# A change to a kernel

A Trainium2 kernel in raw Bass. Each change is traced through the code before it is run; then its result is given, and at the end why.

## The inputs

From the reference program:

~~~python
kernel_name = 'mk_conv_preact_d2_conv_nhwc512_r2_5e03ec'
_drawn_inputs = setup_inputs
def setup_inputs(seed: int=0):
    np.random.seed(seed)
    _w = jnp.asarray
    def _rec_inputs():
        import jax
        import jax.numpy as jnp
        _gk = jax.random.key(seed)
        x = -0.0003929 + 0.9999 * jax.random.normal(jax.random.fold_in(_gk, 1), (8, 32, 32, 256), jnp.float32)
        return x
    x = _rec_inputs()
    def _L0_conv_setup():
        import jax, jax.numpy as jnp
        import numpy as np
        DIM = 256
        NUM_HEADS = 8
        B, NW, W = (8, 32, 32)
        key = jax.random.key(seed)
        k1, k2, k3 = jax.random.split(key, 3)
        x = jax.random.normal(k1, (B, NW, W, DIM), dtype=jnp.float32)
        w_qkv = jax.random.normal(k2, (DIM, 3 * DIM), dtype=jnp.float32) * DIM ** (-0.5)
        w_proj = jax.random.normal(k3, (DIM, DIM), dtype=jnp.float32) * DIM ** (-0.5)
        b_proj = jnp.zeros((DIM,), dtype=jnp.float32)
        return {'x': x, 'w_qkv': w_qkv, 'w_proj': w_proj, 'b_proj': b_proj}
    _L0_conv_all = _L0_conv_setup()
    _L0_conv_in = {k: v for k, v in _L0_conv_all.items() if k in ('w_qkv', 'w_proj', 'b_proj')}
    del _L0_conv_all
    def _L1_conv_setup():
        import jax, jax.numpy as jnp
        import numpy as np
        key = jax.random.key(seed)
        k1, k2, k3, k4, k5 = jax.random.split(key, 5)
        B, H, W, C = (4, 32, 32, 256)
        ratio = 8
        d = C // ratio
        x = jax.random.normal(k1, (B, H, W, C), dtype=jnp.float32)
        Wq = jax.random.normal(k2, (C, d), dtype=jnp.float32) * np.sqrt(2.0 / C)
        Wk = jax.random.normal(k3, (C, d), dtype=jnp.float32) * np.sqrt(2.0 / C)
        Wv = jax.random.normal(k4, (C, C), dtype=jnp.float32) * np.sqrt(2.0 / C)
        gamma = jax.random.normal(k5, (1,), dtype=jnp.float32)
        return {'x': x, 'Wq': Wq, 'Wk': Wk, 'Wv': Wv, 'gamma': gamma}
    _L1_conv_all = _L1_conv_setup()
    _L1_conv_in = {k: v for k, v in _L1_conv_all.items() if k in ('Wq', 'Wk', 'Wv', 'gamma')}
    del _L1_conv_all
    return {'x': x, 'L0_conv_w_qkv': _L0_conv_in['w_qkv'], 'L0_conv_w_proj': _L0_conv_in['w_proj'], 'L0_conv_b_proj': _L0_conv_in['b_proj'], 'L1_conv_Wq': _L1_conv_in['Wq'], 'L1_conv_Wk': _L1_conv_in['Wk'], 'L1_conv_Wv': _L1_conv_in['Wv'], 'L1_conv_gamma': _L1_conv_in['gamma']}
def setup_inputs(seed=0):
    import zlib
    import numpy as np
    out = dict(_drawn_inputs(seed))
    spreads = {'L0_conv_b_proj': (0.0, 0.1)}
    factors = {}
    for name, (base, spread) in spreads.items():
        noise = np.random.default_rng([zlib.crc32(name.encode()), seed]).standard_normal(out[name].shape)
        drawn = base * np.exp(spread * noise) if base else spread * noise
        out[name] = jnp.asarray(drawn.astype(out[name].dtype))
    for name, factor in factors.items():
        out[name] = (out[name] * factor).astype(out[name].dtype)
    return out
~~~

## The kernel

This version passes the check below. Parts that the changes do not touch are left out, as marked.

~~~python
import concourse.bass as bass
from concourse import mybir
from contextlib import ExitStack
F32 = mybir.dt.float32
F16 = mybir.dt.float16
ALU = mybir.AluOpType
ACT = mybir.ActivationFunctionType
X = mybir.AxisListType.X
P = 128
IMAGES, TOKENS, CH = 8, 1024, 256
TILES = TOKENS // P
CT = CH // P
CHUNK = 512
CHUNKS = TOKENS // CHUNK
TPC = CHUNK // P
HEADS, DH = 8, 32
WIN = 32
# ... lines 18 to 22 left out
def nth(b, per, n):
    return b * per + n
def build(nc, x, w_qkv, w_proj, b_proj, wq1, wk1, wv1, gamma, ident_d, group_d, masks_d, out):
    x_v = x.rearrange("b (t y) w c -> b t (y w) c", t=TILES)
    out_v = out.rearrange("b (t y) w c -> b t (y w) c", t=TILES)
    with ExitStack() as ctx:
        def sb(name, shape, dt=F32):
            return ctx.enter_context(nc.sbuf_tensor(name, shape, dt))
        def sem(name):
            return ctx.enter_context(nc.semaphore(name))
        ident = sb("ident", [P, P])
        group_avg = sb("group_avg", [P, P])
        masks = sb("masks", [P, 2])
# ... lines 36 to 39 left out
        wqk1_h, wqk1_l = sb("wqk1_h", [P, CT, P], F16), sb("wqk1_l", [P, CT, P], F16)
        wv1_h, wv1_l = sb("wv1_h", [P, CT, CH], F16), sb("wv1_l", [P, CT, CH], F16)
# ... lines 42 to 47 left out
        f_q = sb("f_q", [P, 1])
        f_proj = sb("f_proj", [P, 1])
        f_energy = sb("f_energy", [P, 1])
        f_out = sb("f_out", [P, 1])
        minus_half = sb("minus_half", [P, CT])
        xin = sb("xin", [P, TILES, CH])
# ... lines 54 to 67 stand in the diff
        b_nh, b_nl = sb("b_nh", [P, CT, TOKENS], F16), sb("b_nl", [P, CT, TOKENS], F16)
        b_xT = sb("b_xT", [P, CT, TOKENS])
        qk_h = sb("qk_h", [P, TOKENS], F16)
        qk_hl = sb("qk_hl", [P, TOKENS], F16)
        q_stack = sb("q_stack", [P, TOKENS], F16)
        k_stack = sb("k_stack", [P, TOKENS], F16)
        v_h, v_l = sb("v_h", [P, TILES, VCOL], F16), sb("v_l", [P, TILES, VCOL], F16)
        max_neg = sb("max_neg", [P, TILES])
        max_hl = sb("max_hl", [P, TILES, 2], F16)
        ident_h = sb("ident_h", [P, P], F16)
        e32 = sb("e32", [P, 2, TOKENS])
        e_h, e_l = sb("e_h", [P, TILES, TOKENS], F16), sb("e_l", [P, TILES, TOKENS], F16)
        y_inv = sb("y_inv", [P, TILES])
        y_fac = sb("y_fac", [P, TILES])
        norm = {k: dict(st=sb(k + "st", [P, CT, CHUNKS, 6]), mv=sb(k + "mv", [P, CT, 2]),
# ... lines 83 to 92 left out
        pa = ctx.enter_context(nc.psum_tensor("pa", [P, 4, CHUNK], F32))
        pb = ctx.enter_context(nc.psum_tensor("pb", [P, 4, CHUNK], F32))
# ... lines 95 to 105 left out
        s_pool = sem("s_pool")
        a_load = [sem(f"a_load{c}") for c in range(CHUNKS)]
        a_xb = sem("a_xb")
        a_x1 = sem("a_x1")
        a_s = sem("a_s")
        a_o = sem("a_o")
        a_y = sem("a_y")
        a_qk = sem("a_qk")
# ... lines 114 to 119 stand in the diff
        a_exp = sem("a_exp")
        a_sum = sem("a_sum")
# ... lines 122 to 127 stand in the diff
        b_copy = sem("b_copy")
        b_qk = sem("b_qk")
        b_qkh = sem("b_qkh")
        b_qkl = sem("b_qkl")
# ... lines 132 to 142 left out
        b_exp = sem("b_exp")
# ... lines 144 to 150 left out
        n_ = {k: {e: sem(f"{k}n_{e}") for e in (
# ... lines 152 to 162 left out
            "r",
            "nb",
            "xn",
# ... lines 166 to 173 stand in the diff
        def all_steps(eng, first, second):
            def peeled(half, i):
                half(i, *(0 <= n < IMAGES for n in (i, i - 1, i + 1, i + 2)))
# ... lines 177 to 179 left out
            with eng.Fori(2, IMAGES - 3) as i:
                first(i, True, True, True, True)
                second(i, True, True, True, True)
            for i in range(IMAGES - 3, IMAGES + 1):
# ... lines 184 to 190 left out
        def last_image(b):
            return isinstance(b, int) and b == IMAGES - 1
        def result_bank(b, it):
            if last_image(b):
                it = it % 6
# ... lines 196 to 204 stand in the diff
            eng.nop(nofuse=True)
            eng.dma_start(dst[2 * j:2 * j + 2].rearrange("t p c -> p t c"), y[:, 2 * j:2 * j + 2, :]).then_inc(b_out[j], 16)
        block = ctx.enter_context(nc.Block())
        @block.sync
        def _(sp):
            sp.dma_start(ident[:], ident_d).then_inc(s_const, 16)
            def load(b):
                for c in range(CHUNKS):
                    after(sp, n_["a"]["tr"], nth(b, 4, 0))
                    sp.nop(nofuse=True)
                    after(sp, a_xb, nth(b, 1, 0))
                    sp.nop(nofuse=True)
                    src = x_v[b] if isinstance(b, int) else x_v[bass.ds(b, 1)].rearrange("o t p c -> (o t) p c")
                    sp.dma_start(xin[:, c * TPC:(c + 1) * TPC, :],
                                 src[c * TPC:(c + 1) * TPC].rearrange("t p c -> p t c")).then_inc(a_load[c], 16)
            def b_stacks(b):
                sp.wait_ge(b_qkl, nth(b, 2, 2))
                sp.nop(nofuse=True)
                after(sp, b_st, nth(b, 8, 0))
                sp.nop(nofuse=True)
                sp.dma_start(q_stack[0:64, :], qk_hl[0:64, :]).then_inc(b_stack, 16)
                sp.dma_start(k_stack[32:96, :], qk_hl[64:128, :]).then_inc(b_stack, 16)
                sp.dma_start(q_stack[64:96, :], qk_hl[0:32, :]).then_inc(b_stack, 16)
                sp.dma_start(k_stack[0:32, :], qk_hl[64:96, :]).then_inc(b_stack, 16)
            def a_regroup(b):
                sp.wait_ge(a_ol, nth(b, 2, 2))
                sp.nop(nofuse=True)
                after(sp, a_y, nth(b, 4, 0))
# ... lines 233 to 250 stand in the diff
                sp.wait_ge(b_out[j], nth(IMAGES, 16, 0))
        @block.tensor
        def _(pe):
            def transposes(k, b, jobs):
                u = bufs[k]
                for j in jobs:
                    c, ct = divmod(j, CT)
                    if k == "a":
                        bank = j
                        pe.wait_ge(a_load[c], nth(b, 16, 16))
                        after(pe, a_sub, nth(b, 2, 0))
                    else:
                        bank = 2 + j % 2
                        pe.wait_ge(a_x1, nth(b, 4, 2 * (c + 1)))
                        if j < 2:
                            after(pe, b_vl, nth(b, 4, j - 1))
                        else:
                            pe.wait_ge(u["s_xt"], nth(b, 4, j - 1))
                    for t in range(TPC):
                        last = nc.tensor.transpose(u["ps"][:, bank, t * P:(t + 1) * P],
                                                   u["src"][:, c * TPC + t, ct * P:(ct + 1) * P], ident[:])
                    last.then_inc(u["s_tr"], 1)
# ... lines 273 to 280 stand in the diff
                pe.wait_ge(u["s_var"], nth(b, 1, 1))
                nc.tensor.matmul(pb[:, 3, u["col"]:u["col"] + CT], group_avg[:], u["e"][:], start=True, stop=True).then_inc(u["s_gv"], 1)
            def project_T(out_ap, wh, wl, cols, c, nh, nl):
                tok = slice(c * CHUNK, (c + 1) * CHUNK)
                for ct in range(CT):
                    last = split3(out_ap, (wh[:, ct, cols], wl[:, ct, cols]), (nh[:, ct, tok], nl[:, ct, tok]),
                                  start=(ct == 0), stop=(ct == CT - 1))
                return last
            def project(out_ap, lhs, wh, wl, cols):
                for ct in range(CT):
                    last = split3(out_ap, (lhs[0][:, ct], lhs[1][:, ct]), (wh[:, ct, cols], wl[:, ct, cols]),
                                  start=(ct == 0), stop=(ct == CT - 1))
                return last
            def a_project_qk(b, c, ds):
                for d in ds:
                    pe.wait_ge(n_["a"]["nl"], nth(b, 4, 2 * c + 2))
                    if c == 0:
                        after(pe, a_ol, nth(b, 2, 0))
                    elif d < 2:
                        pe.wait_ge(a_qe, nth(b, 4, d + 1))
                    elif isinstance(b, int) and b == 0:
                        pe.wait_ge(a_ke, nth(b, 4, d - 1))
                    else:
                        pe.wait_ge(a_x1, nth(b, 4, d - 3))
                    project_T(pa[:, d, :], wqkv_h, wqkv_l, slice(d * P, (d + 1) * P), c, a_nh, a_nl).then_inc(a_qk, 1)
            def a_project_v(b, js):
                for j in js:
                    if j < 2:
                        after(pe, b_exp, nth(b, 8, -8))
                    else:
                        pe.wait_ge(a_ve, nth(b, 4, j - 1))
                    for t in range(2):
                        tok = slice((2 * j + t) * P, (2 * j + t + 1) * P)
# ... lines 314 to 357 stand in the diff
                    pe.wait_ge(a_ox, nth(b, 256, 256))
                    if j >= 2:
                        pe.wait_ge(a_x1, nth(b, 4, j - 1))
                    elif b_next:
                        pe.wait_ge(a_ke, nth(b, 4, j + 5))
                    for t in range(2):
                        h = 2 * j + t
# ... lines 365 to 373 stand in the diff
                        pe.wait_ge(n_["a"]["ve"], nth(b, 1, 3))
                    if j < 2:
                        after(pe, b_y, nth(b, 8, j - 1))
                    else:
                        pe.wait_ge(b_vl, nth(b, 4, j - 1))
                    for t in range(2):
                        tok = slice((2 * j + t) * P, (2 * j + t + 1) * P)
                        last = project(pb[:, 2 + j % 2, t * CH:(t + 1) * CH], (b_nh[:, :, tok], b_nl[:, :, tok]), wv1_h, wv1_l, slice(0, CH))
# ... lines 382 to 391 stand in the diff
                    last = nc.tensor.matmul(pb[:, c, :], k_stack[0:96, it * P:(it + 1) * P],
                                            q_stack[0:96, c * CHUNK:(c + 1) * CHUNK], start=True, stop=True)
                last.then_inc(b_s, 1)
            def b_max_rows(b):
                pe.wait_ge(b_mxl, nth(b, 1, 1))
                for it in range(TILES):
                    last = nc.tensor.matmul(pb[96:98, it // TPC, (it % TPC) * P:(it % TPC + 1) * P],
                                            max_hl[:, it, :], ident_h[:], start=True, stop=True)
                last.then_inc(b_row, 1)
            def b_energy_T(b, jt):
                if jt == 0:
                    pe.wait_ge(b_rows, nth(b, 1, 1))
                else:
                    pe.wait_ge(b_exp, nth(b, 8, jt))
                for c in range(CHUNKS):
                    last = nc.tensor.matmul(pb[:, c, :], q_stack[0:98, jt * P:(jt + 1) * P],
                                            k_stack[0:98, c * CHUNK:(c + 1) * CHUNK], start=True, stop=True)
                last.then_inc(b_st, 1)
            def b_output(b, it, b_next, jts=range(TILES)):
                if last_image(b):
                    pe.wait_ge(b_el, nth(b, 8, jts[-1] + 1))
                    if it >= 6:
                        pe.wait_ge(b_y, nth(b, 8, it - 5))
                elif jts[0] == 0:
# ... lines 416 to 423 stand in the diff
                for jt in jts:
                    last = split3(result_bank(b, it)[:, 0:CH + 1], (e_h[:, jt, rows], e_l[:, jt, rows]),
                                  (v_h[:, jt, 0:CH + 1], v_l[:, jt, 0:CH + 1]), start=(jt == 0), stop=(jt == TILES - 1))
                if jts[-1] == TILES - 1:
                    last.then_inc(b_pv, 1)
# ... lines 429 to 452 stand in the diff
            def outputs_behind(b, jts):
                for jt in jts:
                    if jt == 0:
# ... lines 456 to 458 left out
            def second(i, b, o, m, f):
# ... lines 460 to 485 left out
                if b: b_energy_T(i, 7)
                if last_image(i): outputs_behind(i, range(4, 8))
                if f: a_project_qk(i + 2, 1, (2,))
# ... lines 489 to 500 stand in the diff
            pe.wait_ge(s_diag, 1)
            nc.tensor.matmul(pb[:, 1, 0:5], ones5[:], wmax_diag[:], start=True, stop=True).then_inc(s_unit_ps, 1)
            first(-2, False, False, False, True)
# ... lines 504 to 510 stand in the diff
        def _(act):
            def copy_T(k, b, jobs):
                u = bufs[k]
# ... lines 514 to 544 stand in the diff
                    after(act, a_o, nth(b, 1, 0))
                    nc.scalar.activation(v_tok[:, 2 * j:2 * j + 2, :].rearrange("p t n -> p (t n)"), pb[:, j % 2, :], ACT.Copy).then_inc(a_ve, 1)
            def a_exponential(b, c):
                act.wait_ge(a_sub, nth(b, 2, c + 1))
                nc.scalar.activation(s32[:, c, :], s32[:, c, :], ACT.Exp).then_inc(a_exp, 1)
            def a_out_high(b):
                act.wait_ge(a_o, nth(b, 1, 1))
                after(act, a_ox, nth(b, 256, 0))
                for g in range(2):
                    last = nc.scalar.activation(out_parts(0, g), out_banks(g), ACT.Copy)
                last.then_inc(a_oh, 1)
# ... lines 556 to 562 stand in the diff
                    after(act, b_pv, nth(b, 8, 0))
                    nc.scalar.activation(v_h[:, 2 * j:2 * j + 2, 0:CH], pb[:, 2 + j % 2, :].rearrange("p (t n) -> p t n", t=2), ACT.Copy).then_inc(b_vh, 1)
            def b_rows_in(b):
                act.wait_ge(b_row, nth(b, 1, 1))
                nc.scalar.activation(k_stack[96:98, :], pb[96:98, 0:2, :].rearrange("p a n -> p (a n)"), ACT.Copy).then_inc(b_rows, 1)
            def b_exponential(b, jt):
                act.wait_ge(b_st, nth(b, 8, jt + 1))
                after(act, b_el, nth(b, 8, jt - 1))
                src = pb[:, 0:2, :].rearrange("p a n -> p (a n)")
                if jt not in DVE_HIGH:
                    nc.scalar.activation(e_h[:, jt, :], src, ACT.Exp, scale=f_energy[:, 0:1])
                nc.scalar.activation(e32[:, jt % 2, :], src, ACT.Exp, scale=f_energy[:, 0:1]).then_inc(b_exp, 1)
# ... lines 575 to 581 stand in the diff
                if b: b_rows_in(i)
                if b: b_v_high(i, (1,))
                if b: b_exponential(i, 0)
                if o: store_pair(act, i - 1, 3)
# ... lines 586 to 592 left out
                if f: a_copy_q(i + 2, 1)
                for jt in range(5, 7):
                    if b: b_exponential(i, jt)
# ... lines 596 to 604 stand in the diff
            act.dma_start(wv1_f, wv1.rearrange("(a p) n -> p a n", p=P)).then_inc(s_wv1, 16)
            act.dma_start(group_avg[:], group_d).then_inc(s_const, 16)
            act.dma_start(masks[:], masks_d).then_inc(s_const, 16)
            act.dma_start(bias[:], b_proj.rearrange("(o n) -> o n", o=1).broadcast_to([P, CH])).then_inc(s_const, 16)
            act.dma_start(gam[:], gamma.rearrange("(o n) -> o n", o=1).broadcast_to([P, 1])).then_inc(s_const, 16)
            def weights_high(ns):
                for n in ns:
                    w, h, l, u = scaled[n]
                    nc.scalar.activation(h, w, ACT.Copy, scale=unit_inv[:, u:u + 1]).then_inc(s_high, 1)
# ... lines 614 to 620 left out
        def _(dve):
            def stats(k, b, chunks=range(CHUNKS)):
                u = bufs[k]
                for c in chunks:
                    for ct in range(CT):
                        dve.wait_ge(u["s_xt"], nth(b, 4, c * CT + ct + 1))
                        nc.vector.bn_stats(u["st"][:, ct, c, :], u["xT"][:, ct, c * CHUNK:(c + 1) * CHUNK]).then_inc(u["s_bn"], 1)
# ... lines 628 to 631 left out
                for ct in range(CT):
                    nc.vector.bn_aggr(u["mv"][:, ct, :], u["st"][:, ct].rearrange("p c s -> p (c s)")).then_inc(u["s_mv"], 1)
            def group_mean(k, b):
                u = bufs[k]
                dve.wait_ge(u["s_gm"], nth(b, 1, 1))
                nc.vector.tensor_scalar(u["gm"][:], pb[:, 2, u["col"]:u["col"] + CT], -1.0, None, ALU.mult).then_inc(u["s_gmc"], 1)
# ... lines 638 to 643 left out
            def group_scale(k, b):
                u = bufs[k]
                dve.wait_ge(u["s_gv"], nth(b, 1, 1))
                nc.vector.tensor_scalar(u["ve"][:], pb[:, 3, u["col"]:u["col"] + CT], EPS, None, ALU.add).then_inc(u["s_ve"], 1)
            def norm_high(k, b):
                u = bufs[k]
                for c in range(CHUNKS):
                    for ct in range(CT):
# ... lines 652 to 672 stand in the diff
                dve.wait_ge(a_sum, nth(b, 2, c + 1))
# ... lines 674 to 680 stand in the diff
                nc.vector.tensor_tensor(out_parts(1, g), out_banks(g), out_parts(0, g), ALU.subtract).then_inc(a_ol, 1)
            def a_residual(b, js):
                dve.wait_ge(a_xb, nth(b, 1, 1))
                after(dve, n_["b"]["tr"], nth(b, 4, 0))
                for j in js:
                    after(dve, b_copy, nth(b, 4, j - 3))
                    dve.wait_ge(a_y, nth(b, 4, j + 1))
                    nc.vector.scalar_tensor_tensor(x1[:, 2 * j:2 * j + 2, :].rearrange("p t n -> p (t n)"), pa[:, 2 + j % 2, :], f_proj[:, 0:1],
                                                   xb[:, 2 * j:2 * j + 2, :].rearrange("p t n -> p (t n)"), ALU.mult, ALU.add).then_inc(a_x1, 1)
            def b_qk_low(b):
                after(dve, b_stack, nth(b, 64, 0))
# ... lines 692 to 698 stand in the diff
                    dve.wait_ge(b_vh, nth(b, 4, j + 1))
                    nc.vector.tensor_tensor(v_l[:, 2 * j:2 * j + 2, 0:CH], pb[:, 2 + j % 2, :].rearrange("p (t n) -> p t n", t=2),
                                            v_h[:, 2 * j:2 * j + 2, 0:CH], ALU.subtract).then_inc(b_vl, 1)
            def b_maximum(b, it):
                dve.wait_ge(b_s, nth(b, 8, it + 1))
                nc.vector.tensor_reduce(max_neg[:, it:it + 1], pb[:, 0:2, :].rearrange("p a n -> p (a n)"),
                                        X, ALU.max, negate=True).then_inc(b_max, 1)
            def b_max_split(b):
# ... lines 707 to 709 left out
                nc.vector.scalar_tensor_tensor(max_hl[:, :, 1], max_neg[:], 1.0 / ROW_SCALE, max_hl[:, :, 0],
                                               ALU.mult, ALU.subtract).then_inc(b_mxl, 1)
            def b_exp_low(b, jt):
                dve.wait_ge(b_exp, nth(b, 8, jt + 1))
# ... lines 714 to 716 left out
                nc.vector.tensor_tensor(e_l[:, jt, :], e32[:, jt % 2, :], e_h[:, jt, :], ALU.subtract).then_inc(b_el, 1)
            def b_result(b, it):
                dve.wait_ge(b_copy, nth(b, 4, it // 2 + 1))
                dve.wait_ge(b_pv, nth(b, 8, it + 1))
                nc.vector.reciprocal(y_inv[:, it:it + 1], result_bank(b, it)[:, CH:CH + 1]).then_inc(b_yinv, 1)
                dve.wait_ge(b_yinv, nth(b, 8, it + 1))
                nc.vector.tensor_tensor(y_fac[:, it:it + 1], y_inv[:, it:it + 1], f_out[:, 0:1], ALU.mult).then_inc(b_yfac, 1)
                dve.wait_ge(b_yfac, nth(b, 8, it + 1))
                nc.vector.scalar_tensor_tensor(y[:, it, :], result_bank(b, it)[:, 0:CH], y_fac[:, it:it + 1], y[:, it, :],
# ... lines 726 to 741 stand in the diff
                if b: b_maximum(i, 4)
                if f: group_mean("a", i + 2)
                if o: b_result(i - 1, 4)
                if b: b_maximum(i, 5)
                if f: group_scale("a", i + 2)
                if o: b_result(i - 1, 5)
                if b: b_maximum(i, 6)
                if f: norm_high("a", i + 2)
                if o: b_result(i - 1, 6)
                if b: b_maximum(i, 7)
                if b: b_max_split(i)
                if o: b_result(i - 1, 7)
# ... lines 754 to 786 left out
            for n, w, landed, count in ((0, wqkv_f, s_wqkv, 16), (1, wp_f, s_wp, 16), (2, wqk1_f[:, :, 0:32], s_wqk1, 64),
                                        (3, wqk1_f[:, :, 64:96], s_wqk1, 64), (4, wv1_f, s_wv1, 16)):
                dve.wait_ge(landed, count)
                last = nc.vector.tensor_reduce(wmax[:, n:n + 1], w, mybir.AxisListType.XY, ALU.max, apply_absolute_value=True)
            last.then_inc(s_wmax, 1)
# ... lines 792 to 805 left out
            def weights_low(ns):
                for n in ns:
                    w, h, l, u = scaled[n]
                    dve.wait_ge(s_high, n + 1)
                    nc.vector.scalar_tensor_tensor(l, w, unit_inv[:, u:u + 1], h, ALU.mult, ALU.subtract).then_inc(s_ready, 1)
# ... lines 811 to 816 left out
        def _(pool):
            def rstd(k, b):
                u = bufs[k]
# ... lines 820 to 823 left out
            def norm_low(k, b):
                u = bufs[k]
                for c in range(CHUNKS):
                    for ct in range(CT):
# ... lines 828 to 834 stand in the diff
                after(pool, a_x1, nth(b, 4, 0))
                nc.gpsimd.tensor_tensor(xb[:], xin[:], bias[:].unsqueeze(1).broadcast_to([P, TILES, CH]), ALU.add).then_inc(a_xb, 1)
            def a_probabilities(b, c):
                pool.wait_ge(a_inv, nth(b, 2, c + 1))
                v = s32[:, c, :].rearrange("p (n k) -> p n k", k=WIN)
                nc.gpsimd.tensor_tensor(v, v, a_rinv[:, c, :].unsqueeze(2).broadcast_to([P, 32, WIN]), ALU.mult).then_inc(a_prob, 1)
            def b_keep(b, j):
                pool.wait_ge(a_x1, nth(b, 4, j + 1))
                after(pool, b_out[j], nth(b, 16, 0))
                pool.nop(nofuse=True)
                nc.gpsimd.tensor_copy(y[:, 2 * j:2 * j + 2, :], x1[:, 2 * j:2 * j + 2, :]).then_inc(b_copy, 1)
# ... lines 846 to 858 left out
            nc.gpsimd.memset(q_stack[96:128, :], ROW_SCALE).then_inc(s_pool, 1)
            pool.wait_ge(s_pool, 1)
            nc.gpsimd.memset(k_stack[96:128, :], 0.0).then_inc(s_pool, 1)
            pool.wait_ge(s_pool, 2)
# ... lines 863 to 869 stand in the diff
            all_steps(pool, first, second)
_INS = ["x", "L0_conv_w_qkv", "L0_conv_w_proj", "L0_conv_b_proj", "L1_conv_Wq", "L1_conv_Wk", "L1_conv_Wv", "L1_conv_gamma"]
def kernel(**inputs):
# ... lines 873 to 881 left out
    masks = _np.zeros((P, 2), _np.float32)
    masks[32:64, 0] = masks[96:128, 0] = -1.0
    masks[97, 1] = -1.0
# ... lines 885 to 890 left out
~~~

## The check

Each version is built for the chip and then run in the instruction-level simulator with its race detector on. The run must end, and the outputs must be finite and agree with the reference within bounds. A version can fail by a data race, a semaphore race, a deadlock, NaN or inf, wrong values, a read of memory that it has not written, or a refusal by the build. The simulator fills memory that was never written with NaN and refuses most reads of bytes that still belong to an earlier tile. The race detector takes semaphore waits and drains, with what follows from them, as order. Queue order serves between TensorE's matmuls and transposes, except in the row-tile case below; on another engine it does not order a compute instruction's write after an earlier compute instruction's read, whatever the distance. It also counts as data races, when nothing orders them, two engines on one PSUM bank and 32-partition quadrant, reads included; two matmuls from different row tiles of one tiling mode into one bank and quadrant; and two Pool instructions in which different Q7 cores both read or both write the same 16 partitions, the cores being counted from each operand's start partition. A wait on an engine's compute instruction covers its earlier compute instructions. Most reads of SBUF or PSUM bytes last written under another tensor's name are refused, padding included.

## Change 1, to the kernel above

~~~diff
--- before.py
+++ after.py
@@ -54,14 +54,16 @@
         xb = sb("xb", [P, TILES, CH])
         x1 = sb("x1", [P, TILES, CH])
         a_xT = sb("a_xT", [P, CT, TOKENS])
-        xn32 = sb("xn32", [P, CHUNKS * CT, CHUNK])
         a_nh, a_nl = sb("a_nh", [P, CT, TOKENS], F16), sb("a_nl", [P, CT, TOKENS], F16)
         qkT = sb("qkT", [P, 4, TOKENS])
         v_tok = sb("v_tok", [P, TILES, CH])
-        s32 = sb("s32", [P, CHUNKS, TPC * CH])
-        pT = sb("pT", [P, CHUNKS, TPC * CH])
-        o_src = sb("o_src", [P, 4, 2, 2, 2, P], F16)
-        o_dst = sb("o_dst", [P, 4, 2, 2, 2, P], F16)
+        before_turn = sb("before_turn", [P, CHUNKS * TPC * CH])
+        s32 = before_turn[:].rearrange("p (c n) -> p c n", c=CHUNKS)
+        o_src = before_turn[:].bitcast(F16).rearrange("p (u s l g n) -> p u s l g n", u=2, s=4, l=2, g=2)
+        turned = sb("turned", [P, CHUNKS * TPC * CH])
+        pT = turned[:].rearrange("p (c n) -> p c n", c=CHUNKS)
+        o_dst = turned[:].bitcast(F16).rearrange("p (r u l g n) -> p r u l g n", r=4, u=2, l=2, g=2)
+        diag = sb("diag", [P, 2, 4, TOKENS])
         a_rmax, a_rsum = sb("a_rmax", [P, CHUNKS, 32]), sb("a_rsum", [P, CHUNKS, 32])
         a_rinv = sb("a_rinv", [P, CHUNKS, 32])
         y = sb("y", [P, TILES, CH])
@@ -114,6 +116,7 @@
         a_v = sem("a_v")
         a_qe = sem("a_qe")
         a_ke = sem("a_ke")
+        a_kd = [sem(f"a_kd{c}") for c in range(CHUNKS)]
         a_ve = sem("a_ve")
         a_max = sem("a_max")
         a_sub = sem("a_sub")
@@ -122,6 +125,7 @@
         a_inv = sem("a_inv")
         a_prob = sem("a_prob")
         a_pt = sem("a_pt")
+        a_pd = [sem(f"a_pd{c}") for c in range(CHUNKS)]
         a_oh = sem("a_oh")
         a_ol = sem("a_ol")
         a_ox = sem("a_ox")
@@ -166,8 +170,8 @@
             "nh",
             "nl",
         )} for k in "ab"}
-        bufs = {"a": dict(src=xin, xT=a_xT, xn=xn32, nh=a_nh, nl=a_nl, ps=pa, col=384, **norm["a"], **{"s_" + k: v for k, v in n_["a"].items()}),
-                "b": dict(src=x1, xT=b_xT, xn=xn32, nh=b_nh, nl=b_nl, ps=pb, col=0, **norm["b"], **{"s_" + k: v for k, v in n_["b"].items()})}
+        bufs = {"a": dict(src=xin, xT=a_xT, nh=a_nh, nl=a_nl, ps=pa, col=384, **norm["a"], **{"s_" + k: v for k, v in n_["a"].items()}),
+                "b": dict(src=x1, xT=b_xT, nh=b_nh, nl=b_nl, ps=pb, col=0, **norm["b"], **{"s_" + k: v for k, v in n_["b"].items()})}
         def after(eng, s, value):
             if not (isinstance(value, int) and value <= 0):
                 eng.wait_ge(s, value)
@@ -196,9 +200,9 @@
                 return pa[:, it, :] if it < 4 else pb[:, it - 2, :]
             return pb[:, 2 + it % 2, :]
         def out_banks(g):
-            return pa[:].rearrange("p w (t g su i) -> p g (w t) su i", t=TILES, g=2, i=4)[:, g]
+            return pa[:, 2 * g:2 * g + 2, :].rearrange("p a (n i us) -> p (a n) us i", i=4, us=8)
         def out_parts(part, g):
-            return o_src[:].rearrange("p s u l g (n i) -> p l g n (s u) i", i=4)[:, part, g]
+            return o_src.rearrange("p u s l g (n i) -> p l g n (u s) i", i=4)[:, part, g]
         def store_pair(eng, b, j):
             dst = out_v[b] if isinstance(b, int) else out_v[bass.ds(b, 1)].rearrange("o t p c -> (o t) p c")
             eng.wait_ge(b_y, nth(b, 8, 2 * j + 2))
@@ -233,18 +237,43 @@
                 sp.nop(nofuse=True)
                 for r in range(4):
                     for s in range(4):
-                        sp.dma_start(o_dst[32 * s:32 * s + 32, r], o_src[32 * r:32 * r + 32, s]).then_inc(a_ox, 16)
+                        sp.dma_start(o_dst[32 * s:32 * s + 32, r], o_src[32 * r:32 * r + 32, :, s]).then_inc(a_ox, 16)
+            def k_spread(b, c):
+                sp.wait_ge(a_ke, nth(b, 4, 2 * c + 2))
+                sp.nop(nofuse=True)
+                after(sp, a_o, nth(b, 1, 0))
+                sp.nop(nofuse=True)
+                cols = slice(c * CHUNK, (c + 1) * CHUNK)
+                for r in range(4):
+                    rows = slice(32 * r, 32 * r + 32)
+                    sp.dma_start(diag[rows, :, r, cols], qkT[rows, 2:4, cols]).then_inc(a_kd[c], 16)
+            def p_spread(b, c):
+                sp.wait_ge(a_pt, nth(b, 2, c + 1))
+                sp.nop(nofuse=True)
+                sp.wait_ge(a_s, nth(b, 2, 2))
+                sp.nop(nofuse=True)
+                for w in range(4):
+                    rows = slice(32 * w, 32 * w + 32)
+                    sp.dma_start(diag[rows, c, w, :], pT[rows, c, :]).then_inc(a_pd[c], 16)
             def first(i, b, o, m, f):
-                for j in range(3):
+                if m: p_spread(i + 1, 0)
+                if o: store_pair(sp, i - 1, 0)
+                if m: p_spread(i + 1, 1)
+                for j in (1, 2):
                     if o: store_pair(sp, i - 1, j)
             def second(i, b, o, m, f):
+                more = f and not (isinstance(i, int) and i + 3 >= IMAGES)
                 if m: a_regroup(i + 1)
-                if f and not (isinstance(i, int) and i + 3 >= IMAGES): load(i + 3)
+                if more and not m: load(i + 3)
+                if f: k_spread(i + 2, 0)
+                if f: k_spread(i + 2, 1)
                 if m: b_stacks(i + 1)
+                if more and m: load(i + 3)
             sp.dma_start(wp_f, w_proj.rearrange("(a p) n -> p a n", p=P)).then_inc(s_wp, 16)
             for n, w in enumerate((wq1, wq1, wk1, wk1)):
                 sp.dma_start(wqk1_f[:, :, n * 32:(n + 1) * 32], w.rearrange("(a p) n -> p a n", p=P)).then_inc(s_wqk1, 16)
             load(0)
+            sp.wait_ge(s_pool, 6)
             second(-2, False, False, False, True)
             all_steps(sp, first, second)
             for j in range(4):
@@ -273,8 +302,6 @@
             def group_mean(k, b):
                 u = bufs[k]
                 pe.wait_ge(u["s_mv"], nth(b, 2, 2))
-                if k == "a":
-                    after(pe, b_qkl, nth(b, 2, -2))
                 nc.tensor.matmul(pb[:, 2, u["col"]:u["col"] + CT], group_avg[:], u["mv"][:, :, 0], start=True, stop=True).then_inc(u["s_gm"], 1)
             def group_var(k, b):
                 u = bufs[k]
@@ -314,44 +341,40 @@
                         last = project(pb[:, j % 2, t * CH:(t + 1) * CH], (a_nh[:, :, tok], a_nl[:, :, tok]),
                                        wqkv_h, wqkv_l, slice(2 * CH, 3 * CH))
                     last.then_inc(a_v, 1)
-            def a_scores(b, ts):
-                if ts[0] == 0:
-                    pe.wait_ge(a_qe, nth(b, 4, 4))
-                    pe.wait_ge(a_ke, nth(b, 4, 4))
+            def a_scores(b):
+                pe.wait_ge(a_qe, nth(b, 4, 4))
+                pe.nop(nofuse=True)
+                for c in range(CHUNKS):
+                    pe.wait_ge(a_kd[c], nth(b, 64, 64))
                     pe.nop(nofuse=True)
-                if ts[0] == TPC:
-                    pe.wait_ge(a_sub, nth(b, 2, 1))
-                    pe.nop(nofuse=True)
-                for t in ts:
+                for t in range(TILES):
                     for g in range(2):
                         for w in range(4):
                             n = t * 4 + w
                             tok = slice(n * WIN, (n + 1) * WIN)
-                            for r in range(4):
-                                rows = slice(32 * r, 32 * r + 32)
-                                col = (2 * (t % TPC) + g) * WIN
-                                last = nc.tensor.matmul(pa[32 * w:32 * w + 32, r, col:col + WIN],
-                                                        qkT[rows, g, tok], qkT[rows, 2 + g, tok], start=True, stop=True)
-                if ts[-1] % TPC == TPC - 1:
-                    last.then_inc(a_s, 1)
-            def a_output(b, b_next, ts):
-                if ts[0] == 0:
-                    pe.wait_ge(a_pt, nth(b, 2, 2))
+                            col = (2 * (t % 2) + g) * P
+                            last = nc.tensor.matmul(pa[32 * w:32 * w + 32, t // 2, col:col + P].rearrange("p (r k) -> p r k", r=4),
+                                                    qkT[:, g, tok], diag[:, g, :, tok], start=True, stop=True)
+                    if t % TPC == TPC - 1:
+                        last.then_inc(a_s, 1)
+            def a_output(b, b_next, c):
+                if c == 0:
+                    pe.wait_ge(a_sub, nth(b, 2, 2))
                     pe.nop(nofuse=True)
                     if b_next:
                         pe.wait_ge(n_["a"]["xt"], nth(b, 4, 8))
                         pe.nop(nofuse=True)
-                for t in ts:
+                pe.wait_ge(a_pd[c], nth(b, 64, 64))
+                pe.nop(nofuse=True)
+                for t in range(c * TPC, (c + 1) * TPC):
                     for g in range(2):
                         for r in range(4):
                             h = 4 * g + r
-                            blk = (r * 8 + 2 * (t % TPC) + g) * WIN
-                            for w in range(4):
-                                rows = slice(32 * w, 32 * w + 32)
-                                col = (2 * t + g) * WIN
-                                last = nc.tensor.matmul(pa[32 * r:32 * r + 32, w, col:col + WIN], v_tok[rows, t, h * DH:(h + 1) * DH],
-                                                        pT[rows, t // TPC, blk:blk + WIN], start=True, stop=True)
-                if ts[-1] == TILES - 1:
+                            blk = ((t % TPC) * HEADS + h) * WIN
+                            col = (t % TPC) * P
+                            last = nc.tensor.matmul(pa[32 * r:32 * r + 32, 2 * g + c, col:col + P].rearrange("p (w q) -> p w q", w=4),
+                                                    v_tok[:, t, h * DH:(h + 1) * DH], diag[:, c, :, blk:blk + WIN], start=True, stop=True)
+                if c == CHUNKS - 1:
                     last.then_inc(a_o, 1)
             def a_projection(b, b_next, js):
                 for j in js:
@@ -365,9 +388,13 @@
                         lhs = [o_dst[:, h % 4, :, part, h // 4, :] for part in (0, 1)]
                         last = project(pa[:, 2 + j % 2, t * CH:(t + 1) * CH], lhs, wp_h, wp_l, slice(0, CH))
                     last.then_inc(a_y, 1)
-            def b_project_qk(b, c):
+            def b_project_qk(b, b_next, c):
                 pe.wait_ge(n_["b"]["nl"], nth(b, 4, 2 * c + 2))
-                project_T(pb[:, 2 + c, :], wqk1_h, wqk1_l, slice(0, P), c, b_nh, b_nl).then_inc(b_qk, 1)
+                if b_next:
+                    pe.wait_ge(a_ve, nth(b, 4, 7 + c))
+                else:
+                    after(pe, b_exp, nth(b, 8, 0))
+                project_T(pb[:, c, :], wqk1_h, wqk1_l, slice(0, P), c, b_nh, b_nl).then_inc(b_qk, 1)
             def b_project_v(b, f, js):
                 for j in js:
                     if f and j == 0:
@@ -382,10 +409,8 @@
                     last.then_inc(b_v, 1)
             def b_energy(b, it, b_next):
                 pe.wait_ge(b_stack, nth(b, 64, 64))
-                if it == 0 and b_next:
-                    pe.wait_ge(a_ve, nth(b, 4, 8))
-                elif it == 0:
-                    after(pe, b_exp, nth(b, 8, 0))
+                if it == 0:
+                    pe.wait_ge(b_qkl, nth(b, 2, 2))
                 else:
                     pe.wait_ge(b_max, nth(b, 8, it))
                 for c in range(CHUNKS):
@@ -416,8 +441,6 @@
                     pe.wait_ge(b_el, nth(b, 8, 8))
                     if it >= 2:
                         pe.wait_ge(b_y, nth(b, 8, it - 1))
-                    elif b_next:
-                        pe.wait_ge(b_qkl, nth(b, 2, 3 + it))
                     else:
                         pe.wait_ge(b_vl, nth(b, 4, 4))
                 rows = slice(it * P, (it + 1) * P)
@@ -429,24 +452,19 @@
             def first(i, b, o, m, f):
                 for it in range(4):
                     if o and not last_image(i - 1): b_output(i - 1, it, b, range(0, 4))
-                    if m and it < 2: a_scores(i + 1, (2 * it + 4,))
                     if b and it == 1: b_energy(i, 0, m)
                     if f and it == 3: transposes("a", i + 2, range(4))
                     if o and not last_image(i - 1): b_output(i - 1, it, b, range(4, 8))
                     if b and it >= 1: b_energy(i, it, m)
-                    if m and it < 2: a_scores(i + 1, (2 * it + 5,))
                 for it in range(4, 8):
                     if o and last_image(i - 1):
                         if it >= 6: b_output(i - 1, it, b)
                         continue
                     if o: b_output(i - 1, it, b, range(0, 4))
-                    late = it == 4 and not f
-                    if m and not late: a_output(i + 1, f, (2 * it - 8,))
+                    if m and it == 5: a_output(i + 1, f, 0)
+                    if m and it == 6: a_output(i + 1, f, 1)
                     if b and it == 7: b_energy(i, it, m)
-                    if m and it == 7: a_output(i + 1, f, (7,))
                     if o: b_output(i - 1, it, b, range(4, 8))
-                    if m and late: a_output(i + 1, f, (0,))
-                    if m and it < 7: a_output(i + 1, f, (2 * it - 7,))
                     if b and it < 7: b_energy(i, it, m)
                     if f and it == 4: group_mean("a", i + 2)
                     if f and it == 5: group_var("a", i + 2)
@@ -489,12 +507,12 @@
                 if f: a_project_qk(i + 2, 1, (3,))
                 if m: transposes("b", i + 1, (2, 3))
                 for j in range(4):
-                    if f: a_scores(i + 2, (j,))
-                    if m and j == 1: group_var("b", i + 1)
+                    if m and j == 2: group_var("b", i + 1)
                     if f: a_project_v(i + 2, (j,))
                     if m and j == 0: group_mean("b", i + 1)
+                if f: a_scores(i + 2)
                 for c in range(CHUNKS):
-                    if m: b_project_qk(i + 1, c)
+                    if m: b_project_qk(i + 1, f, c)
             pe.wait_ge(s_const, 80)
             pe.wait_ge(s_wmax, 1)
             nc.tensor.transpose(pb[0:5, 0, 0:P], wmax[:], ident[:]).then_inc(s_wmaxT, 1)
@@ -504,7 +522,7 @@
             pe.wait_ge(s_ready, 1)
             second(-2, False, False, False, True)
             pe.wait_ge(s_ready, 5)
-            pe.wait_ge(s_pool, 5)
+            pe.wait_ge(s_pool, 6)
             pe.wait_ge(s_ident, 1)
             all_steps(pe, first, second)
         @block.scalar
@@ -514,31 +532,22 @@
                 for j in jobs:
                     c, ct = divmod(j, CT)
                     act.wait_ge(u["s_tr"], nth(b, 4, j + 1))
+                    if j == 0:
+                        after(act, u["s_nl"], nth(b, 4, 0))
                     nc.scalar.activation(u["xT"][:, ct, c * CHUNK:(c + 1) * CHUNK], u["ps"][:, j if k == "a" else 2 + j % 2, :], ACT.Copy).then_inc(u["s_xt"], 1)
-            def normalise(k, b, last):
+            def normalise(k, b, chunks=range(CHUNKS)):
                 u = bufs[k]
                 act.wait_ge(u["s_nb"], nth(b, 1, 1))
-                for c in range(CHUNKS):
+                for c in chunks:
                     for ct in range(CT):
-                        j = c * CT + ct
-                        if last is not None:
-                            act.wait_ge(n_[last[0]]["nl"], nth(last[1], 4, j + 1))
-                        if k == "a":
-                            src = u["xT"][:, ct, :].rearrange("p (w t k) -> p t w k", w=4, k=WIN)[:, c * TPC:(c + 1) * TPC]
-                            dst = u["xn"][:, j, :].rearrange("p (t w k) -> p t w k", w=4, k=WIN)
-                        else:
-                            src, dst = u["xT"][:, ct, c * CHUNK:(c + 1) * CHUNK], u["xn"][:, j, :]
-                        nc.scalar.activation(dst, src, ACT.Identity,
+                        v = u["xT"][:, ct, c * CHUNK:(c + 1) * CHUNK]
+                        nc.scalar.activation(v, v, ACT.Identity,
                                              scale=u["r"][:, ct:ct + 1], bias=u["nb"][:, ct:ct + 1]).then_inc(u["s_xn"], 1)
             def a_copy_q(b, c):
                 for d in range(2):
                     act.wait_ge(a_qk, nth(b, 8, 4 * c + d + 1))
                     after(act, a_s, nth(b, 2, 0))
-                    for u in range(2):
-                        last = nc.scalar.activation(
-                            qkT[:, d, c * CHUNK:(c + 1) * CHUNK].rearrange("p (n s u i) -> p u n s i", s=4, u=2, i=4)[:, u],
-                            pa[:, d, :].rearrange("p (n i u s) -> p u n s i", s=4, u=2, i=4)[:, u], ACT.Copy, scale=f_q[:, 0:1])
-                    last.then_inc(a_qe, 1)
+                    nc.scalar.activation(qkT[:, d, c * CHUNK:(c + 1) * CHUNK], pa[:, d, :], ACT.Copy, scale=f_q[:, 0:1]).then_inc(a_qe, 1)
             def a_copy_v(b, js):
                 for j in js:
                     act.wait_ge(a_v, nth(b, 4, j + 1))
@@ -556,7 +565,7 @@
             def b_qk_high(b):
                 for c in range(CHUNKS):
                     act.wait_ge(b_qk, nth(b, 2, c + 1))
-                    nc.scalar.activation(qk_h[:, c * CHUNK:(c + 1) * CHUNK], pb[:, 2 + c, :], ACT.Copy).then_inc(b_qkh, 1)
+                    nc.scalar.activation(qk_h[:, c * CHUNK:(c + 1) * CHUNK], pb[:, c, :], ACT.Copy).then_inc(b_qkh, 1)
             def b_v_high(b, js):
                 for j in js:
                     act.wait_ge(b_v, nth(b, 4, j + 1))
@@ -575,7 +584,7 @@
             def first(i, b, o, m, f):
                 if m: a_exponential(i + 1, 1)
                 if f: copy_T("a", i + 2, range(4))
-                if f: normalise("a", i + 2, ("b", i) if b else ("a", i + 1) if m else None)
+                if f: normalise("a", i + 2)
                 if m: a_out_high(i + 1)
             def second(i, b, o, m, f):
                 if b: b_v_high(i, (0,))
@@ -596,9 +605,10 @@
                 if m: copy_T("b", i + 1, (0, 1))
                 if b: b_exponential(i, 7)
                 if m: copy_T("b", i + 1, (2, 3))
-                if f: a_copy_v(i + 2, (0, 1))
-                if m: normalise("b", i + 1, ("a", i + 2) if f else ("b", i))
-                if f: a_copy_v(i + 2, (2, 3))
+                if f: a_copy_v(i + 2, (0, 1, 2))
+                if m: normalise("b", i + 1, (0,))
+                if f: a_copy_v(i + 2, (3,))
+                if m: normalise("b", i + 1, (1,))
                 if m: b_qk_high(i + 1)
                 if f: a_exponential(i + 2, 0)
             act.dma_start(wqkv_f, w_qkv.rearrange("(a p) n -> p a n", p=P)).then_inc(s_wqkv, 16)
@@ -652,21 +662,21 @@
                         j = c * CT + ct
                         dve.wait_ge(u["s_xn"], nth(b, 4, j + 1))
                         after(dve, a_v if k == "a" else b_v, nth(b, 4, 0))
-                        nc.vector.tensor_copy(u["nh"][:, ct, c * CHUNK:(c + 1) * CHUNK], u["xn"][:, j, :]).then_inc(u["s_nh"], 1)
+                        nc.vector.tensor_copy(u["nh"][:, ct, c * CHUNK:(c + 1) * CHUNK], u["xT"][:, ct, c * CHUNK:(c + 1) * CHUNK]).then_inc(u["s_nh"], 1)
             def a_copy_k(b, c):
                 for d in range(2, 4):
                     dve.wait_ge(a_qk, nth(b, 8, 4 * c + d + 1))
                     after(dve, a_s, nth(b, 2, 0))
                     nc.vector.tensor_copy(qkT[:, d, c * CHUNK:(c + 1) * CHUNK], pa[:, d, :]).then_inc(a_ke, 1)
-            heads4 = dict(n=8, k=WIN)
             def a_maximum(b, c):
                 dve.wait_ge(a_s, nth(b, 2, c + 1))
-                s = pa[:, :, 0:CH].rearrange("p r (n k) -> p r n k", **heads4)
-                m = a_rmax[:, c, :].rearrange("p (r n) -> p r n", r=4)
-                nc.vector.tensor_reduce(m, s, X, ALU.max).then_inc(a_max, 1)
+                s = pa[:, 2 * c:2 * c + 2, :].rearrange("p a (n k) -> p (a n) k", k=WIN)
+                nc.vector.tensor_reduce(a_rmax[:, c, :], s, X, ALU.max).then_inc(a_max, 1)
                 dve.wait_ge(a_max, nth(b, 2, c + 1))
-                nc.vector.tensor_tensor(s32[:, c, :].rearrange("p (r n k) -> p r n k", r=4, k=WIN), s,
-                                        m.unsqueeze(3).broadcast_to([P, 4, 8, WIN]), ALU.subtract).then_inc(a_sub, 1)
+                if c == 0:
+                    after(dve, a_ox, nth(b, 256, 0))
+                nc.vector.tensor_tensor(s32[:, c, :].rearrange("p (n k) -> p n k", k=WIN), s,
+                                        a_rmax[:, c, :].unsqueeze(2).broadcast_to([P, 32, WIN]), ALU.subtract).then_inc(a_sub, 1)
             def a_row_sum(b, c):
                 dve.wait_ge(a_exp, nth(b, 2, c + 1))
                 nc.vector.tensor_reduce(a_rsum[:, c, :], s32[:, c, :].rearrange("p (n k) -> p n k", k=WIN), X, ALU.add).then_inc(a_sum, 1)
@@ -674,7 +684,7 @@
                 nc.vector.reciprocal(a_rinv[:, c, :], a_rsum[:, c, :]).then_inc(a_inv, 1)
             def a_transpose(b, c):
                 dve.wait_ge(a_prob, nth(b, 2, c + 1))
-                after(dve, a_o, nth(b, 1, 0))
+                after(dve, a_y, nth(b, 4, 0))
                 nc.vector.transpose(pT[:, c, :], s32[:, c, :]).then_inc(a_pt, 1)
             def a_out_low(b, g):
                 dve.wait_ge(a_oh, nth(b, 1, 1))
@@ -692,7 +702,7 @@
                 for c in range(CHUNKS):
                     dve.wait_ge(b_qkh, nth(b, 2, c + 1))
                     cols = slice(c * CHUNK, (c + 1) * CHUNK)
-                    nc.vector.scalar_tensor_tensor(qk_hl[:, cols], qk_h[:, cols], masks[:, 0:1], pb[:, 2 + c, :],
+                    nc.vector.scalar_tensor_tensor(qk_hl[:, cols], qk_h[:, cols], masks[:, 0:1], pb[:, c, :],
                                                    ALU.mult, ALU.add).then_inc(b_qkl, 1)
             def b_v_low(b, js):
                 for j in js:
@@ -726,16 +736,16 @@
                                                ALU.mult, ALU.add).then_inc(b_y, 1)
             def first(i, b, o, m, f):
                 if m: a_row_sum(i + 1, 0)
+                if m: a_maximum(i + 1, 1)
                 if o: b_result(i - 1, 0)
                 if m: a_transpose(i + 1, 0)
                 if b: b_maximum(i, 0)
+                if m: a_row_sum(i + 1, 1)
+                if o: b_result(i - 1, 1)
                 if b: b_maximum(i, 1)
-                if o: b_result(i - 1, 1)
-                if m: a_maximum(i + 1, 1)
+                if m: a_transpose(i + 1, 1)
                 if b: b_maximum(i, 2)
-                if m: a_row_sum(i + 1, 1)
                 if o: b_result(i - 1, 2)
-                if m: a_transpose(i + 1, 1)
                 if b: b_maximum(i, 3)
                 if o: b_result(i - 1, 3)
                 if f: stats("a", i + 2)
@@ -828,7 +838,7 @@
                         j = c * CT + ct
                         cols = slice(c * CHUNK, (c + 1) * CHUNK)
                         pool.wait_ge(u["s_nh"], nth(b, 4, j + 1))
-                        nc.gpsimd.tensor_tensor(u["nl"][:, ct, cols], u["xn"][:, j, :], u["nh"][:, ct, cols], ALU.subtract).then_inc(u["s_nl"], 1)
+                        nc.gpsimd.tensor_tensor(u["nl"][:, ct, cols], u["xT"][:, ct, cols], u["nh"][:, ct, cols], ALU.subtract).then_inc(u["s_nl"], 1)
             def add_bias(b):
                 for c in range(CHUNKS):
                     pool.wait_ge(a_load[c], nth(b, 16, 16))
@@ -863,7 +873,8 @@
             nc.gpsimd.memset(v_h[:, :, CH:VCOL], 1.0).then_inc(s_pool, 1)
             nc.gpsimd.memset(v_l[:, :, CH:VCOL], 0.0).then_inc(s_pool, 1)
             nc.gpsimd.memset(minus_half[:], -0.5).then_inc(s_pool, 1)
-            pool.wait_ge(s_pool, 5)
+            nc.gpsimd.memset(diag[:], 0.0).then_inc(s_pool, 1)
+            pool.wait_ge(s_pool, 6)
             pool.wait_ge(s_const, 80)
             first(-2, False, False, False, True)
             second(-2, False, False, False, True)
~~~

### Trace

1. Hunks in order.
- SBUF: `xn32` goes. `s32`/`o_src` become views of `before_turn`, `pT`/`o_dst` views of `turned`. `diag` [P,2,4,1024] fp32 is new.
- Semaphores `a_kd[c]`, `a_pd[c]` are new, and `bufs` loses `xn`.
- `out_banks`/`out_parts` get new index orders.
- SP: regroup slice, `k_spread`, `p_spread`, load order, a wait on `s_pool` 6.
- PE: `group_mean` loses a `b_qkl` wait; `a_scores`/`a_output` use K=128 against `diag`; `b_project_qk` moves to pb banks 0/1; `b_energy` and `b_output` waits change; schedule.
- ACT: normalise in place in `xT`, no token permutation, qk read from `pb[:, c]`.
- DVE: reads `xT`, new `a_maximum`, `a_transpose` waits on `a_y`, reordered `first`.
- Pool: `norm_low` reads `xT`; memset of `diag`.

2. Do the indices give the same mathematics? `out_v`'s tile h, partition n*4+i must hold head h, window n, query q=8i+4u+s, at channel (4u+s)*32+dh. Scores for window n=4t+w go to partitions 32w, bank t//2, column (2(t%2)+g)*128+32r+k. At t=7, g=1 that is bank 3, columns 384–511. `a_maximum(c)` reads banks 2c, 2c+1, so block index is (t%4)*8+4g+r, which equals `((t % TPC) * HEADS + h)`. The 32x32 transpose puts key k at partition 32w+k. Output goes to bank 2g+c, column (t%4)*128+32w+q. `out_banks(g)` splits it into window 16c+4(t%4)+w, i, us. `out_parts` files that at [u, s, l, g, 4n+i], and the DMA takes s to partitions 32s and r to `o_dst` slot r. `lhs[:, ct]` is u. The channel is 128u+32s+dh, as required; removing both old permutations is consistent.

3. Is `diag` block diagonal at each read? `nc.gpsimd.memset(diag[:], 0.0)` fills it. `k_spread` writes `diag[rows, :, r, cols]` on rows 32r; `p_spread` writes `diag[rows, c, w, :]` on rows 32w. Both touch only [32r rows, :, r], so the off-diagonal zeros persist. SP waits `s_pool` 6 before its first `k_spread`; PE's `a_scores(0)` in `second(-2)` waits `a_kd`, which follows it.

4. Can the two uses of `diag` collide? `k_spread(b)` waits `a_o` b: output b-1 has finished reading. `p_spread(b)` waits `a_s` 2b+2: scores b have finished reading, and these had waited both `a_kd` at 64b+64. Four DMAs of 16 make 64 per chunk. PE waits the full count before `a_s`, so image b+1's increments cannot fill image b's wait. `a_copy_k(b)` waits `a_s` 2b before overwriting qkT, which covers the DMA's read.

5. Do the shared buffers overlap in time? `before_turn`: `a_out_high(b)` waits `a_o`, behind `a_pd`, behind both `a_pt`, so s32 is dead. Next image's `tensor_tensor` into s32 comes `after(dve, a_ox, nth(b, 256, 0))`. `turned`: `a_regroup(b)` waits `a_ol` 2b+2, behind `a_o` and `a_pd`, so pT has been read. `a_transpose(b)` waits `a_y` 4b, when `o_dst` has been read. Both views carry their base tensor's name. The bitcast count is 4096 = 2·4·2·2·128 for `o_src`.

6. In-place `xT`: can `normalise` overwrite what `bn_stats` still reads? It waits `s_nb`, downstream of the aggregated statistics. `copy_T` at j==0 waits `s_nl` 4b, and `nl` follows `nh`, so both DVE and Pool have finished. Later jobs follow on ACT behind that wait.

7. pb banks. `b_project_qk(b, c)` writes bank c. With a next image it waits `a_ve` 4b+7+c: image b+1's j=0..2 for bank 0, all four for bank 1; j=2 used bank 0 and j=3 bank 1. The earlier `a_project_v` on PE had already waited `b_exp` for image b-1. Without a next image it waits `b_exp` 8b. `b_energy(0)` waits `b_qkl` 2b+2, so the ACT and DVE readers are finished.

8. Is bank 2/3 exposed by the waits removed from `b_output` and `group_mean`? Bank 2/3 is last written in `second` by transposes and group matmuls of b. PE then waits `n_["b"]["nl"]`, behind `xn`, `nb` and `group_scale`'s read, before `first`. For `group_mean("a")` at it==4, `b_output(4)` waited `b_y` for result 2, and DVE runs its `group_mean` before `b_result` 4. Nothing is open there.

9. pa banks. `a_scores` waits `a_qe` 4 and, through `a_kd`, `a_ke` 4. `a_maximum(0)` reads banks 0, 1 while t=4..7 write banks 2, 3. Transposes of i+2 wait `a_sub` for both chunks of i+1; `a_output` waits `xt` 4b+8. Scores and outputs use K=128 with 32-column tiles, so no different row tiles arise.

10. Is there a cycle? SP `first`: `p_spread(i+1,0)`, `store_pair(0)` needing results 0 and 1, `p_spread(i+1,1)`. DVE order: max1, result0, transpose0, max b0, row_sum1, result1, max b1, transpose1. PE gives energy 0 before output 1 and energy 1 at it==1; output 2 needs only `b_y` 1. `a_output` at it==5 and 6 comes later. SP `second`: `k_spread` before `b_stacks`, whose `b_qkl` follows `a_scores`; load(i+3) is needed only in the next `first`. ACT's `a_copy_v(3)` sits behind normalise chunk 0, which needs `group_var`, issued at j==2 before `a_project_v(2)`; `a_project_v(3)` needs only `a_ve` 2. Pool's order and part of DVE's `second` are left out.

11. Space, per partition. Out: `xn32`, `s32`, `pT`, `o_src`, `o_dst`, 8192 each = 40960. In: 8192+8192+32768 = 49152. Growth is 8192. Printed totals after: thirteen 8 KiB groups 106496; qkT 16384; diag 32768; e_h/e_l 32768; v about 8256; f16 weights about 11264; constants and small tensors about 4150. That is near 212100 against about 212992. VCOL and the fp32 weight staging are left out, so the sum cannot be closed exactly; it is tight.

12. Forecast: the riskiest new access is `p_spread` writing `diag` over the keys, closed by `sp.wait_ge(a_s, nth(b, 2, 2))`. No printed line shows a fault; the residual doubt is space. A pass is expected.

Verdict before the run: it passes the check (chance of passing: 80 in 100).

### Result

The version passed the check. It also gave the right result on a Trainium2 chip.

## Why change 1 passed

A near version failed with a semaphore race:

~~~text
SemaphoreRace: PE (I-834) waits for semaphore $135 a_pd >= 64, which can be met by SP (I-93) (incremented it to 16), SP (I-94) (incremented it to 32), SP (I-95) (incremented it to 48), SP (I-96) (incremented it to 64) and also by SP (I-101) (incremented it to 80), SP (I-102) (incremented it to 96), SP (I-103) (incremented it to 112), SP (I-104) (incremented it to 128): on hardware the wait may pass after either.
~~~

From that version to this one:

~~~diff
--- before.py
+++ after.py
@@ -117,5 +117,5 @@
         a_qe = sem("a_qe")
         a_ke = sem("a_ke")
-        a_kd = sem("a_kd")
+        a_kd = [sem(f"a_kd{c}") for c in range(CHUNKS)]
         a_ve = sem("a_ve")
         a_max = sem("a_max")
@@ -126,5 +126,5 @@
         a_prob = sem("a_prob")
         a_pt = sem("a_pt")
-        a_pd = sem("a_pd")
+        a_pd = [sem(f"a_pd{c}") for c in range(CHUNKS)]
         a_oh = sem("a_oh")
         a_ol = sem("a_ol")
@@ -247,5 +247,5 @@
                 for r in range(4):
                     rows = slice(32 * r, 32 * r + 32)
-                    sp.dma_start(diag[rows, :, r, cols], qkT[rows, 2:4, cols]).then_inc(a_kd, 16)
+                    sp.dma_start(diag[rows, :, r, cols], qkT[rows, 2:4, cols]).then_inc(a_kd[c], 16)
             def p_spread(b, c):
                 sp.wait_ge(a_pt, nth(b, 2, c + 1))
@@ -255,5 +255,5 @@
                 for w in range(4):
                     rows = slice(32 * w, 32 * w + 32)
-                    sp.dma_start(diag[rows, c, w, :], pT[rows, c, :]).then_inc(a_pd, 16)
+                    sp.dma_start(diag[rows, c, w, :], pT[rows, c, :]).then_inc(a_pd[c], 16)
             def first(i, b, o, m, f):
                 if m: p_spread(i + 1, 0)
@@ -345,6 +345,7 @@
                 pe.wait_ge(a_qe, nth(b, 4, 4))
                 pe.nop(nofuse=True)
-                pe.wait_ge(a_kd, nth(b, 128, 128))
-                pe.nop(nofuse=True)
+                for c in range(CHUNKS):
+                    pe.wait_ge(a_kd[c], nth(b, 64, 64))
+                    pe.nop(nofuse=True)
                 for t in range(TILES):
                     for g in range(2):
@@ -364,5 +365,5 @@
                         pe.wait_ge(n_["a"]["xt"], nth(b, 4, 8))
                         pe.nop(nofuse=True)
-                pe.wait_ge(a_pd, nth(b, 128, 64 * c + 64))
+                pe.wait_ge(a_pd[c], nth(b, 64, 64))
                 pe.nop(nofuse=True)
                 for t in range(c * TPC, (c + 1) * TPC):
~~~

The weak place is the wait of `a_output(b, b_next, 0)` before it reads `diag[:, 0]`. SP issues `p_spread(b, 0)` and `p_spread(b, 1)` with no wait on the first group's DMAs between them, so chunk 1's four DMAs can be in flight while PE still waits for chunk 0. With `a_pd = [sem(f"a_pd{c}") ...]` and `then_inc(a_pd[c], 16)`, four increments of 16 make exactly the 64 of `pe.wait_ge(a_pd[c], nth(b, 64, 64))`. The next image's increments to the same semaphore wait for `a_s` at 2(b+1)+2, which PE reaches only after `a_output(b)`.

The near version kept one `a_pd` and waited `nth(b, 128, 64 * c + 64)`. Its message names that case: `a_pd >= 64` can be met by I-93 to I-96 and also by I-101 to I-104, likely the DMAs of chunks 0 and 1. The rule is in the message and in the Trainium skill's DMA page: two DMAs in flight on one semaphore can fill each other's count, so PE could read `diag` before chunk 0 has landed.

The near `a_kd` wait took all 128 of both chunks at once; the message does not name it.

The trace in hindsight. Step 4 decided it: 64 per chunk, and an `a_s` wait that keeps image b+1's increments behind image b's wait. It did not ask whether chunk 1 of the same image could fill chunk 0's wait, which is the near version's fault; the separate semaphores it listed in step 1 close that. Step 11 rested on the left-out VCOL and fp32 weight staging; the pass settles that the build finds space. Step 10 left part of DVE's `second` and Pool's order open; the run ended, so no deadlock lies there.

To carry over. Where a change makes several groups of DMAs feed one consumer and the consumer waits for each group in turn, check that no later group's DMAs can be in flight on the same semaphore when an earlier group's count is awaited, unless they are ordered after the earlier group's increments.
